# A change to a kernel

A Trainium2 kernel in Tile for eight cores. Each change is traced through the code before it is run; then its result is given, and at the end why.

## The inputs

From the reference program:

~~~python
kernel_name = 'mk_prb_d1_jaxref_r4_92fa31'
~~~

The reference program's inputs, by name, type and shape, before any split over the cores:

~~~text
L0_attn_x: bfloat16 [2, 1024, 512]
L0_attn_Wq: bfloat16 [512, 512]
L0_attn_Wk: bfloat16 [512, 512]
L0_attn_Wv: bfloat16 [512, 512]
L0_attn_Wo: bfloat16 [512, 512]
L0_ffn_router_weight: bfloat16 [8, 512]
L0_ffn_e_score_correction_bias: bfloat16 [8]
L0_ffn_gate_w: bfloat16 [8, 352, 512]
L0_ffn_up_w: bfloat16 [8, 352, 512]
L0_ffn_down_w: bfloat16 [8, 512, 352]
L0_ffn_shared_gate_w: bfloat16 [704, 512]
L0_ffn_shared_up_w: bfloat16 [704, 512]
L0_ffn_shared_down_w: bfloat16 [512, 704]
~~~

## The kernel

This version passes the check below.

~~~python
import concourse.bass as bass
from concourse import masks, mybir
BF = mybir.dt.bfloat16
F32 = mybir.dt.float32
ALU = mybir.AluOpType
ACTF = mybir.ActivationFunctionType
AX = mybir.AxisListType
GROUPS = [list(range(8))]
T = 1024
NT = 8
D = 512
KB = 4
E = 8
IE = 88
IS = 176
FH = E * IE + IS
NF = 7
HD = 32
def input_shard_spec():
    q = ("core_b", "hbm")
    return {
        "L0_attn_x": ("core_a", None, None),
        "L0_attn_Wq": (q, None),
        "L0_attn_Wk": (q, None),
        "L0_attn_Wv": (q, None),
        "L0_attn_Wo": (None, q),
        "L0_ffn_gate_w": (None, q, None),
        "L0_ffn_up_w": (None, q, None),
        "L0_ffn_down_w": (None, None, q),
        "L0_ffn_shared_gate_w": (q, None),
        "L0_ffn_shared_up_w": (q, None),
        "L0_ffn_shared_down_w": (None, q),
    }
def frows(t):
    return min(128, FH - 128 * t)
def kernel(tc, ins, outs):
    nc = tc.nc
    out = outs[0]
    x = ins["L0_attn_x"][0]
    cwD = nc.dram_tensor("cw_bounce", [E, T], BF)
    from contextlib import ExitStack
    with ExitStack() as st:
        cst = st.enter_context(tc.sbuf_pool(name="cst", bufs=1))
        big = st.enter_context(tc.sbuf_pool(name="big", bufs=1))
        wk = st.enter_context(tc.sbuf_pool(name="wk", bufs=3))
        pp = st.enter_context(tc.sbuf_pool(name="pp", bufs=4))
        ps = st.enter_context(tc.psum_pool(name="ps", bufs=1))
        def mm(shape, dt=F32, name="mm"):
            return ps.tile(shape, dt, name=name, tag="mm", bufs=4)
        def sp(shape, name="sp"):
            return ps.tile(shape, F32, name=name, tag="sp", bufs=2)
        xs = big.tile([128, NT, D], BF, name="xs")
        xv = x.rearrange("(t p) f -> p t f", p=128)
        for i in range(4):
            nc.sync.dma_start(out=xs[:, 2 * i:2 * i + 2, :], in_=xv[:, 2 * i:2 * i + 2, :])
        wqkv = big.tile([128, 3, D], BF, name="wqkv")
        for i, n in enumerate(("Wq", "Wk", "Wv")):
            nc.scalar.dma_start(out=wqkv[:, i, :], in_=ins["L0_attn_" + n][:, :])
        rw = cst.tile([E, D], BF, name="rw")
        nc.scalar.dma_start(out=rw[:], in_=ins["L0_ffn_router_weight"][:, :])
        bias_b = cst.tile([128, E], BF, name="bias_b")
        nc.scalar.dma_start(out=bias_b[:], in_=ins["L0_ffn_e_score_correction_bias"][:].partition_broadcast(128))
        def load_rows(name, shname):
            w = big.tile([128, NF, D], BF, name="nat_" + name)
            flat = ins["L0_ffn_" + name][:, :, :].rearrange("e i d -> (e i) d")
            nc.sync.dma_start(out=w[:, 0:5, :], in_=flat[0:640].rearrange("(t p) d -> p t d", p=128))
            nc.sync.dma_start(out=w[0:64, 5, :], in_=flat[640:704])
            sh = ins["L0_ffn_" + shname]
            nc.sync.dma_start(out=w[64:128, 5, :], in_=sh[0:64, :])
            nc.sync.dma_start(out=w[0:112, 6, :], in_=sh[64:176, :])
            return w
        gn = load_rows("gate_w", "shared_gate_w")
        un = load_rows("up_w", "shared_up_w")
        wo = big.tile([128, KB, 128], BF, name="wo")
        nc.sync.dma_start(out=wo[:], in_=ins["L0_attn_Wo"][:, :].rearrange("(b p) f -> p b f", p=128))
        dn = big.tile([128, KB, FH], BF, name="dn")
        dw = ins["L0_ffn_down_w"]
        for b in range(KB):
            nc.sync.dma_start(
                out=dn[:, b, 0:E * IE].rearrange("p (e j) -> p e j", e=E),
                in_=dw[:, 128 * b:128 * b + 128, :].rearrange("e p j -> p e j"))
        nc.sync.dma_start(out=dn[:, :, E * IE:FH],
                          in_=ins["L0_ffn_shared_down_w"][:, :].rearrange("(b p) f -> p b f", p=128))
        ident = cst.tile([128, 128], BF, name="ident")
        masks.make_identity(nc, ident[:])
        mhalf = cst.tile([128, NT], F32, name="mhalf")
        nc.gpsimd.memset(mhalf[:], -0.5)
        gtie = cst.tile([128, NT, 4], F32, name="gtie")
        etie = cst.tile([128, NT, E], F32, name="etie")
        ezer = cst.tile([128, NT, E], F32, name="ezer")
        nc.gpsimd.iota(etie[:], pattern=[[0, NT], [1, E]], base=0, channel_multiplier=0,
                       allow_small_or_imprecise_dtypes=True)
        nc.gpsimd.tensor_scalar(out=gtie[:], in0=etie[:, :, 0:4], scalar1=-2.0 ** -22, scalar2=None, op0=ALU.mult)
        nc.gpsimd.tensor_scalar(out=ezer[:], in0=etie[:], scalar1=-1e-30, scalar2=None, op0=ALU.mult)
        nc.gpsimd.tensor_scalar(out=etie[:], in0=etie[:], scalar1=-2.0 ** -22, scalar2=1.0, op0=ALU.mult, op1=ALU.add)
        ones = cst.tile([128, 32], BF, name="ones")
        nc.vector.memset(ones[:], 1.0)
        neg1 = cst.tile([128, 128], BF, name="neg1")
        nc.vector.memset(neg1[:], -1.0)
        mA = cst.tile([128, 4, 128], BF, name="mA")
        mB = cst.tile([128, 32], BF, name="mB")
        tA = cst.tile([128, 4, 128], BF, name="tA")
        tB = cst.tile([128, 32], BF, name="tB")
        i32 = cst.tile([128, 32], BF, name="i32")
        for tl in (mA, tA):
            nc.gpsimd.memset(tl[:].rearrange("p a b -> p (a b)").bitcast(F32), 0.0)
        nc.gpsimd.memset(mB[:], -30000.0)
        nc.gpsimd.memset(tB[:], -30000.0)
        for g in range(4):
            r = slice(32 * g, 32 * g + 32)
            nc.gpsimd.affine_select(out=mB[r, :], in_=mB[r, :], pattern=[[1, 32]], compare_op=ALU.is_ge,
                                    fill=0.0, base=0, channel_multiplier=-1)
            nc.gpsimd.affine_select(out=tB[r, :], in_=tB[r, :], pattern=[[-1, 32]], compare_op=ALU.is_ge,
                                    fill=0.0, base=0, channel_multiplier=1)
        def build_masks():
            with nc.allow_low_precision("sums of a one and zeros"):
                nc.vector.tensor_reduce(out=i32[:], in_=ident[:].rearrange("p (g c) -> p c g", g=4), axis=AX.X,
                                        op=ALU.add)
            for b in range(4):
                nc.vector.tensor_copy(mA[:, b, 32 * b:32 * b + 31], i32[:, 1:32])
                nc.vector.tensor_copy(tA[:, b, 32 * b + 1:32 * b + 32], i32[:, 0:31])
                if b > 0:
                    nc.vector.tensor_copy(mA[:, b, 0:32 * b], i32[:, 0:1].broadcast_to([128, 32 * b]))
                if b < 3:
                    nc.vector.tensor_copy(tA[:, b, 32 * b + 32:128], i32[:, 31:32].broadcast_to([128, 96 - 32 * b]))
        qT = big.tile([128, T], BF, name="qT")
        kT = big.tile([128, T], BF, name="kT")
        vS = big.tile([128, NT, 128], BF, name="vS")
        mx = big.tile([128, NT, 128], BF, name="mx")
        nc.gpsimd.memset(mx[:].rearrange("p a b -> p (a b)").bitcast(F32), 0.0)
        mT = big.tile([128, T], BF, name="mT")
        order = tc.manual_schedule(engines={mybir.EngineType.PE})
        st.enter_context(order)
        wT = big.tile([128, 3, KB, 128], BF, name="wT")
        woT = big.tile([128, D], BF, name="woT")
        rwT = cst.tile([128, KB, E], BF, name="rwT")
        pt = mm([128, KB, E], BF, "pt")
        for k in range(KB):
            nc.tensor.transpose(pt[:, k, :], rw[:, 128 * k:128 * k + 128], ident[0:E, 0:E])
        nc.scalar.copy(rwT[:], pt[:])
        pt = mm([128, 2, KB, 128], BF, "pt")
        for i in range(2):
            for k in range(KB):
                nc.tensor.transpose(pt[:, i, k, :], wqkv[:, i, 128 * k:128 * k + 128], ident[:])
        nc.scalar.copy(wT[:, 0:2], pt[:])
        pt = mm([128, KB, 128], BF, "pt")
        for k in range(KB):
            nc.tensor.transpose(pt[:, k, :], wqkv[:, 2, 128 * k:128 * k + 128], ident[:])
        nc.scalar.copy(wT[:, 2], pt[:])
        xnT = big.tile([128, KB, T], BF, name="xnT")
        mv = cst.tile([128, NT, 2], F32, name="mv")
        rstd = cst.tile([128, NT], F32, name="rstd")
        lg = sp([128, 2, 512], "lg")[:, 0, 0:NT * E].rearrange("p (t e) -> p t e", e=E)
        def ln_stats(t0):
            for t in (t0, t0 + 1):
                stt = wk.tile([128, 6], F32, name="stt")
                nc.vector.bn_stats(stt[:], xs[:, t, :])
                nc.vector.bn_aggr(mv[:, t, :], stt[:])
            ts = slice(t0, t0 + 2)
            nc.vector.tensor_scalar(out=rstd[:, ts], in0=mv[:, ts, 1], scalar1=1e-5, scalar2=None, op0=ALU.add)
            nc.gpsimd.tensor_tensor(rstd[:, ts], rstd[:, ts], mhalf[:, ts], ALU.pow)
        def ln_tile(t):
            xn = wk.tile([128, D], BF, name="xn")
            nc.vector.tensor_scalar(out=xn[:], in0=xs[:, t, :], scalar1=mv[:, t, 0:1], scalar2=rstd[:, t:t + 1],
                                    op0=ALU.subtract, op1=ALU.mult)
            pt = mm([128, KB, 128], BF, "pt")
            for k in range(KB):
                nc.tensor.transpose(pt[:, k, :], xn[:, 128 * k:128 * k + 128], ident[:])
            nc.scalar.copy(xnT[:, :, 128 * t:128 * t + 128], pt[:])
        def proj_qk(i, n):
            cs = slice(512 * n, 512 * n + 512)
            qp = mm([128, 512], F32, "qp")
            for k in range(KB):
                nc.tensor.matmul(qp[:], lhsT=wT[:, i, k, :], rhs=xnT[:, k, cs], start=(k == 0), stop=(k == KB - 1))
            if i == 0:
                nc.scalar.mul(qT[:, cs], qp[:], HD ** -0.5)
            else:
                nc.vector.tensor_copy(kT[:, cs], qp[:])
        def proj_v(n):
            vp = mm([128, 4, 128], F32, "vp")
            for t in range(4):
                for k in range(KB):
                    nc.tensor.matmul(vp[:, t, :], lhsT=xnT[:, k, 512 * n + 128 * t:512 * n + 128 * t + 128],
                                     rhs=wT[:, 2, k, :], start=(k == 0), stop=(k == KB - 1))
            nc.scalar.copy(vS[:, 4 * n:4 * n + 4, :], vp[:])
        def router(t):
            for k in range(KB):
                nc.tensor.matmul(lg[:, t, :], lhsT=xnT[:, k, 128 * t:128 * t + 128], rhs=rwT[:, k, :],
                                 start=(k == 0), stop=(k == KB - 1))
        for t0 in range(0, NT, 2):
            ln_stats(t0)
            ln_tile(t0)
            ln_tile(t0 + 1)
            if t0 == 4:
                proj_qk(0, 0)
        for t in range(NT):
            router(t)
        proj_qk(1, 0)
        proj_v(0)
        proj_qk(0, 1)
        proj_qk(1, 1)
        proj_v(1)
        build_masks()
        CWB = big.tile([128, NF - 1, T], BF, name="CWB")
        nc.gpsimd.memset(CWB[64:128, 5, :].bitcast(F32), 1.001937866210938)
        R3 = [128, NT, E]
        score = cst.tile(R3, F32, name="score")
        nc.scalar.activation(score[:], lg[:], ACTF.Tanh, scale=0.5)
        nc.vector.tensor_scalar(out=score[:], in0=score[:], scalar1=0.5, scalar2=0.5, op0=ALU.mult, op1=ALU.add)
        sfc = cst.tile(R3, F32, name="sfc")
        nc.vector.tensor_tensor(sfc[:], score[:], bias_b[:].unsqueeze(1).broadcast_to(R3), ALU.add)
        sft = cst.tile(R3, F32, name="sft")
        nc.vector.tensor_tensor(sft[:], sfc[:], etie[:], ALU.mult)
        def top2(v, n, nm):
            sh = [128, NT, n]
            m1 = wk.tile([128, NT], F32, name=nm + "m1")
            nc.vector.tensor_reduce(out=m1[:], in_=v[:], axis=AX.X, op=ALU.max)
            o1 = wk.tile(sh, F32, name=nm + "o1")
            nc.vector.tensor_tensor(o1[:], v[:], m1[:].unsqueeze(2).broadcast_to(sh), ALU.is_equal)
            nc.vector.scalar_tensor_tensor(out=o1[:], in0=o1[:], scalar=-3e38, in1=v[:], op0=ALU.mult, op1=ALU.add)
            m2 = wk.tile([128, NT], F32, name=nm + "m2")
            nc.vector.tensor_reduce(out=m2[:], in_=o1[:], axis=AX.X, op=ALU.max)
            sl = wk.tile(sh, F32, name=nm + "s")
            nc.vector.tensor_tensor(sl[:], v[:], m2[:].unsqueeze(2).broadcast_to(sh), ALU.is_ge)
            return sl
        gsum = cst.tile([128, NT, 4], F32, name="gsum")
        sv = sfc[:].rearrange("p t (g s) -> p t g s", s=2)
        nc.vector.tensor_tensor(gsum[:], sv[:, :, :, 0], sv[:, :, :, 1], ALU.add)
        gab = cst.tile([128, NT, 4], F32, name="gab")
        nc.vector.scalar_tensor_tensor(out=gab[:], in0=gsum[:], scalar=-1.0, in1=gsum[:], op0=ALU.mult, op1=ALU.max)
        nc.vector.tensor_tensor(gab[:], gab[:], gtie[:], ALU.mult)
        nc.vector.tensor_tensor(gsum[:], gsum[:], gab[:], ALU.add)
        gsel = top2(gsum, 4, "g")
        msk = cst.tile(R3, F32, name="msk")
        nc.vector.tensor_tensor(msk[:].rearrange("p t (g s) -> p t g s", s=2),
                                sft[:].rearrange("p t (g s) -> p t g s", s=2),
                                gsel[:].unsqueeze(3).broadcast_to([128, NT, 4, 2]), ALU.mult)
        nc.vector.tensor_tensor(msk[:], msk[:], ezer[:], ALU.add)
        esel = top2(msk, E, "e")
        wsel = cst.tile(R3, F32, name="wsel")
        nc.vector.tensor_tensor(wsel[:], score[:], esel[:], ALU.mult)
        wsum = cst.tile([128, NT], F32, name="wsum")
        nc.vector.tensor_reduce(out=wsum[:], in_=wsel[:], axis=AX.X, op=ALU.add)
        nc.vector.tensor_scalar(out=wsum[:], in0=wsum[:], scalar1=1e-20, scalar2=None, op0=ALU.add)
        wrec = cst.tile([128, NT], F32, name="wrec")
        nc.vector.reciprocal(wrec[:], wsum[:])
        cw = cst.tile([128, E, NT], BF, name="cw")
        nc.vector.scalar_tensor_tensor(out=cw[:].rearrange("p e t -> p t e"), in0=wsel[:], scalar=2.5,
                                       in1=wrec[:].unsqueeze(2).broadcast_to(R3), op0=ALU.mult, op1=ALU.mult)
        def spread_weights():
            pt = mm([64, 128], BF, "ptc")
            nc.tensor.transpose(pt[:], cw[:].rearrange("p e t -> p (e t)"), ident[:])
            cwT = cst.tile([64, 128], BF, name="cwT")
            nc.vector.tensor_copy(cwT[:], pt[:])
            nc.sync.dma_start(out=cwD.rearrange("e (t p) -> (e t) p", p=128), in_=cwT[:])
            for t in range(NF - 1):
                f = 128 * t
                while f < min(128 * t + 128, E * IE):
                    e = f // IE
                    f2 = min((e + 1) * IE, 128 * t + 128)
                    nc.sync.dma_start(out=CWB[f - 128 * t:f2 - 128 * t, t, :],
                                      in_=cwD[e:e + 1, :].broadcast_to([f2 - f, T]))
                    f = f2
        pend = {}
        def row_max(qt, chunks=(0, 1)):
            w = 128 * (qt + 1)
            qs = slice(128 * qt, 128 * qt + 128)
            for ci in chunks:
                c = 512 * ci
                if c >= w:
                    continue
                wc = min(512, w - c)
                diag = c + wc == w
                s = [sp([128, 2, 512], "smax") for _ in range(2)]
                for h in range(4):
                    r = slice(32 * h, 32 * h + 32)
                    nc.tensor.matmul(s[h // 2][:, h % 2, 0:wc], lhsT=qT[r, qs], rhs=kT[r, c:c + wc],
                                     start=True, stop=not diag, tile_position=(32 * h, 0))
                if diag:
                    for b in range(4):
                        for h in range(4):
                            r = slice(32 * h, 32 * h + 32)
                            o = wc - 128 + 32 * b
                            nc.tensor.matmul(s[h // 2][:, h % 2, o:o + 32], lhsT=mA[r, b, :], rhs=mB[r, :],
                                             start=False, stop=b == 3, tile_position=(32 * h, 0))
                if w <= 512:
                    dst = [mx[:, qt, 0:64:32], mx[:, qt, 64:128:32]]
                else:
                    m = wk.tile([128, 4], F32, name="mpart", bufs=4)
                    pend.setdefault(qt, []).append(m)
                    dst = [m[:, 0:2], m[:, 2:4]]
                for a in range(2):
                    nc.vector.tensor_reduce(out=dst[a], in_=s[a][:, :, 0:wc], axis=AX.X, op=ALU.max)
                if len(pend.get(qt, ())) == 2:
                    nc.vector.tensor_tensor(mx[:, qt, 0:128:32], pend[qt][0][:], pend[qt][1][:], ALU.max)
        def max_row(qt):
            pt = mm([128, 128], BF, "ptm")
            nc.tensor.transpose(pt[:], mx[:, qt, :], ident[:])
            nc.vector.tensor_copy(mT[:, 128 * qt:128 * qt + 128], pt[:])
        gT = big.tile([128, KB, FH], BF, name="gT")
        uT = big.tile([128, KB, FH], BF, name="uT")
        dT = big.tile([128, NF + 1, D], BF, name="dT")
        hT = big.tile([128, NF, T], BF, name="hT")
        ev = [0]
        def evac(o, i):
            ev[0] += 1
            if ev[0] % 2:
                nc.vector.tensor_copy(o, i)
            else:
                nc.scalar.copy(o, i)
        def wtrans(dst, src, k):
            pt = mm([128, FH], BF, "ptw")
            for t in range(NF):
                r = frows(t)
                nc.tensor.transpose(pt[:, 128 * t:128 * t + r], src[0:r, t, 128 * k:128 * k + 128], ident[0:r, 0:r])
            evac(dst[:, k, :], pt[:])
        def ffn_up(t, n):
            r = frows(t)
            cs = slice(512 * n, 512 * n + 512)
            g = mm([128, 512], F32, "g")
            for k in range(KB):
                nc.tensor.matmul(g[0:r, :], lhsT=gT[:, k, 128 * t:128 * t + r], rhs=xnT[:, k, cs],
                                 start=(k == 0), stop=(k == KB - 1))
            u = mm([128, 512], F32, "u")
            for k in range(KB):
                nc.tensor.matmul(u[0:r, :], lhsT=uT[:, k, 128 * t:128 * t + r], rhs=xnT[:, k, cs],
                                 start=(k == 0), stop=(k == KB - 1))
            a = wk.tile([128, 512], BF, name="sil", bufs=4)
            nc.scalar.activation(a[0:r, :], g[0:r, :], ACTF.Silu)
            nc.vector.tensor_tensor(hT[0:r, t, cs], a[0:r, :], u[0:r, :], ALU.mult)
            if t < NF - 1:
                nc.gpsimd.tensor_tensor(hT[:, t, cs], hT[:, t, cs], CWB[:, t, cs], ALU.mult)
        def wo_trans():
            pt = mm([128, KB, 128], BF, "pto")
            for b in range(KB):
                nc.tensor.transpose(pt[:, b, :], wo[:, b, :], ident[:])
            evac(woT[:], pt[:].rearrange("p b f -> p (b f)"))
        def dn_trans(t):
            n = min(2, NF - t)
            pt = mm([128, 2, KB, 128], BF, "ptd")
            for i in range(n):
                r = frows(t + i)
                for b in range(KB):
                    nc.tensor.transpose(pt[0:r, i, b, :], dn[:, b, 128 * (t + i):128 * (t + i) + r], ident[:])
            r = frows(t + n - 1)
            evac(dT[0:r, t:t + n, :], pt[0:r, 0:n].rearrange("p i b f -> p i (b f)"))
        for k in range(KB):
            wtrans(gT, gn, k)
            if k == 1:
                spread_weights()
            wtrans(uT, un, k)
            row_max(k)
        for k in range(KB):
            max_row(k)
        mixed = {1: (7, 0), 2: (7, 1), 4: (6, 0), 5: (6, 1), 7: (5, 0), 8: (5, 1), 10: (4, 0), 11: (4, 1)}
        up = [(t, n) for t in range(NF) for n in range(2)]
        for i, (t, n) in enumerate(up):
            ffn_up(t, n)
            if i in mixed:
                qt, c = mixed[i]
                row_max(qt, (c,))
            elif i >= 3 and i % 3 == 0:
                max_row(7 - (i // 3 - 1))
            if i == 3:
                wo_trans()
            if i in (6, 9, 10, 12):
                dn_trans({6: 0, 9: 2, 10: 4, 12: 6}[i])
        ysb = big.tile([128, NT, D], F32, name="ysb")
        pTs, poT, oTs = {}, {}, {}
        def scores_t(blk, jp):
            q0 = 256 * blk
            if jp == 0:
                pTs[blk] = pp.tile([128, blk + 1, 4, 512], BF, name="pT", tag=f"pT{blk}", bufs=1)
            pT = pTs[blk]
            diag = jp == blk
            s = [sp([128, 2, 512], "sT") for _ in range(2)]
            rows = [slice(32 * h, 32 * h + 32) for h in range(4)]
            kj = [slice(256 * jp, 256 * jp + 128), slice(256 * jp + 128, 256 * jp + 256)]
            def o(h, a, b):
                return s[h // 2][:, h % 2, a:b]
            for h in range(4):
                m = mT[32 * h:32 * h + 1, q0:q0 + 256]
                if diag:
                    rhs = m.rearrange("p (a b) -> p a b", a=2).unsqueeze(2).broadcast_to([1, 2, 2, 128])
                    dst = s[h // 2][:, h % 2, :].rearrange("p (a c b) -> p a c b", a=2, c=2)
                else:
                    rhs = m.unsqueeze(1).broadcast_to([1, 2, 256])
                    dst = s[h // 2][:, h % 2, :].rearrange("p (a b) -> p a b", a=2)
                nc.tensor.matmul(dst, lhsT=neg1[32 * h:32 * h + 1, :], rhs=rhs, start=True, stop=False,
                                 tile_position=(32 * h, 0))
            c0 = 128 if diag else 0
            for h in range(4):
                nc.tensor.matmul(o(h, c0, c0 + 256), lhsT=kT[rows[h], kj[0]], rhs=qT[rows[h], q0:q0 + 256],
                                 start=False, stop=False, tile_position=(32 * h, 0))
            for h in range(4):
                nc.tensor.matmul(o(h, c0 + 256, 512), lhsT=kT[rows[h], kj[1]], rhs=qT[rows[h], q0 + c0:q0 + 256],
                                 start=False, stop=not diag, tile_position=(32 * h, 0))
            if diag:
                for off in (128, 384):
                    for b in range(4):
                        for h in range(4):
                            c = off + 32 * b
                            nc.tensor.matmul(o(h, c, c + 32), lhsT=tA[rows[h], b, :], rhs=tB[rows[h], :],
                                             start=False, stop=off == 384 and b == 3, tile_position=(32 * h, 0))
            for a in range(2):
                nc.scalar.activation(pT[:, jp, 2 * a:2 * a + 2, c0:512], s[a][:, :, c0:512], ACTF.Exp)
        def down(tt):
            y = mm([128, D], F32, "y")
            for t in range(NF):
                r = frows(t)
                nc.tensor.matmul(y[:], lhsT=hT[0:r, t, 128 * tt:128 * tt + 128], rhs=dT[0:r, t, :],
                                 start=(t == 0), stop=(t == NF - 1))
            nc.vector.scalar_tensor_tensor(out=ysb[:, tt, :], in0=xs[:, tt, :], scalar=0.25, in1=y[:],
                                           op0=ALU.mult, op1=ALU.add)
        def pv(blk):
            pT = pTs[blk]
            po = mm([128, 512], F32, "po")
            nj = 2 * blk + 2
            for den in range(2):
                for j in range(nj):
                    a = 128 if j == nj - 1 else 0
                    c = 256 * (j % 2) if j < 2 * blk else 128 + 256 * (j % 2)
                    for h in range(4):
                        nc.tensor.matmul(po[32 * h:32 * h + 32, 256 * den + a:256 * den + 256],
                                         lhsT=ones[:] if den else vS[:, j, 32 * h:32 * h + 32],
                                         rhs=pT[:, j // 2, h, c:c + 256 - a],
                                         start=(j == 0), stop=(j == nj - 1), tile_position=(0, 32 * h))
            rc = wk.tile([128, 256], F32, name="rc", bufs=2)
            nc.vector.reciprocal(rc[:], po[:, 256:512])
            oT = wk.tile([128, 256], BF, name="oT", bufs=2)
            nc.vector.tensor_tensor(oT[:], po[:, 0:256], rc[:], ALU.mult)
            oTs[blk] = oT
        def finish(blk):
            ych = wk.tile([128, 2, D], BF, name="ych", bufs=2)
            for half in range(2):
                tt = 2 * blk + half
                y = mm([128, D], F32, "yo")
                nc.tensor.matmul(y[:], lhsT=oTs[blk][:, 128 * half:128 * half + 128], rhs=woT[:], start=True, stop=True)
                nc.vector.tensor_tensor(ych[:, half, :], ysb[:, tt, :], y[:], ALU.add)
            recv = wk.tile([128, 8, 2, 64], BF, name="recv", bufs=2)
            red = wk.tile([128, 2, 2, 64], BF, name="red", bufs=2)
            fin = wk.tile([128, 8, 2, 2, 64], BF, name="fin", bufs=2)
            with tc.collective(replica_groups=GROUPS, shared_outs=[recv[:]], sems=1) as cc:
                inc = cc.remote_dma_broadcast_einops(recv[:], ych[:], remote_sem=cc.sems[0],
                                                     rearrange="R p t (S f) -> S p R t f")
                cc.wait_inc(cc.sems[0], inc, acquire=[recv[:]])
            rv = recv[:].rearrange("p (b r) t f -> p b r t f", b=2)
            t2 = wk.tile([128, 2, 2, 2, 64], F32, name="t2", bufs=2)
            nc.vector.tensor_tensor(t2[:], rv[:, :, 0:2], rv[:, :, 2:4], ALU.add)
            nc.vector.tensor_tensor(red[:], t2[:, :, 0], t2[:, :, 1], ALU.add)
            with tc.collective(replica_groups=GROUPS, shared_outs=[fin[:]], sems=1) as cc:
                inc = cc.remote_dma_broadcast_einops(fin[:], red[:], remote_sem=cc.sems[0],
                                                     repeat="R p b t f -> S p R b t f")
                cc.wait_inc(cc.sems[0], inc, acquire=[fin[:]])
            o2 = wk.tile([128, 2, 2, 8, 64], BF, name="o2", bufs=2)
            nc.vector.tensor_copy(o2[:], fin[:].rearrange("p r b t f -> p b t r f"))
            for b in range(2):
                nc.sync.dma_start(
                    out=out[b, 256 * blk:256 * blk + 256].rearrange("(t p) (r f) -> p t r f", p=128, r=8),
                    in_=o2[:, b])
        rounds = [(b, j) for b in range(3, -1, -1) for j in range(b + 1)]
        ydown = {0: [7], 1: [6], 2: [5], 3: [4], 5: [3], 6: [2], 8: [1], 10: [0]}
        ready = None
        for i in range(len(rounds) + 1):
            if i < len(rounds):
                scores_t(*rounds[i])
            done = rounds[i - 1][0] if i and rounds[i - 1][0] == rounds[i - 1][1] else None
            if done is not None:
                pv(done)
            for tt in ydown.get(i, ()):
                down(tt)
            if ready is not None:
                finish(ready)
            ready = done
        finish(ready)
~~~

## The check

Each version is built for the chip and then run in the instruction-level simulator with its race detector on. The run must end, and the outputs must be finite and agree with the reference within bounds. A version can fail by a data race, a semaphore race, a deadlock, NaN or inf, wrong values, a read of memory that it has not written, or a refusal by the build. The simulator fills memory that was never written with NaN and refuses most reads of bytes that still belong to an earlier tile. Tile gives a tile its slot at its first write; tiles of one tag take their slots in the order in which the code first writes them, while other ready work may be reordered; a deadlock over slots is found when the kernel is built.

## Change 1, to the kernel above

~~~diff
--- before.py
+++ after.py
@@ -85,14 +85,6 @@
         masks.make_identity(nc, ident[:])
         mhalf = cst.tile([128, NT], F32, name="mhalf")
         nc.gpsimd.memset(mhalf[:], -0.5)
-        gtie = cst.tile([128, NT, 4], F32, name="gtie")
-        etie = cst.tile([128, NT, E], F32, name="etie")
-        ezer = cst.tile([128, NT, E], F32, name="ezer")
-        nc.gpsimd.iota(etie[:], pattern=[[0, NT], [1, E]], base=0, channel_multiplier=0,
-                       allow_small_or_imprecise_dtypes=True)
-        nc.gpsimd.tensor_scalar(out=gtie[:], in0=etie[:, :, 0:4], scalar1=-2.0 ** -22, scalar2=None, op0=ALU.mult)
-        nc.gpsimd.tensor_scalar(out=ezer[:], in0=etie[:], scalar1=-1e-30, scalar2=None, op0=ALU.mult)
-        nc.gpsimd.tensor_scalar(out=etie[:], in0=etie[:], scalar1=-2.0 ** -22, scalar2=1.0, op0=ALU.mult, op1=ALU.add)
         ones = cst.tile([128, 32], BF, name="ones")
         nc.vector.memset(ones[:], 1.0)
         neg1 = cst.tile([128, 128], BF, name="neg1")
@@ -102,17 +94,17 @@
         tA = cst.tile([128, 4, 128], BF, name="tA")
         tB = cst.tile([128, 32], BF, name="tB")
         i32 = cst.tile([128, 32], BF, name="i32")
-        for tl in (mA, tA):
-            nc.gpsimd.memset(tl[:].rearrange("p a b -> p (a b)").bitcast(F32), 0.0)
-        nc.gpsimd.memset(mB[:], -30000.0)
-        nc.gpsimd.memset(tB[:], -30000.0)
-        for g in range(4):
-            r = slice(32 * g, 32 * g + 32)
-            nc.gpsimd.affine_select(out=mB[r, :], in_=mB[r, :], pattern=[[1, 32]], compare_op=ALU.is_ge,
-                                    fill=0.0, base=0, channel_multiplier=-1)
-            nc.gpsimd.affine_select(out=tB[r, :], in_=tB[r, :], pattern=[[-1, 32]], compare_op=ALU.is_ge,
-                                    fill=0.0, base=0, channel_multiplier=1)
         def build_masks():
+            for tl in (mA, tA):
+                nc.gpsimd.memset(tl[:].rearrange("p a b -> p (a b)").bitcast(F32), 0.0)
+            nc.gpsimd.memset(mB[:], -30000.0)
+            nc.gpsimd.memset(tB[:], -30000.0)
+            for g in range(4):
+                r = slice(32 * g, 32 * g + 32)
+                nc.gpsimd.affine_select(out=mB[r, :], in_=mB[r, :], pattern=[[1, 32]], compare_op=ALU.is_ge,
+                                        fill=0.0, base=0, channel_multiplier=-1)
+                nc.gpsimd.affine_select(out=tB[r, :], in_=tB[r, :], pattern=[[-1, 32]], compare_op=ALU.is_ge,
+                                        fill=0.0, base=0, channel_multiplier=1)
             with nc.allow_low_precision("sums of a one and zeros"):
                 nc.vector.tensor_reduce(out=i32[:], in_=ident[:].rearrange("p (g c) -> p c g", g=4), axis=AX.X,
                                         op=ALU.add)
@@ -127,13 +119,15 @@
         kT = big.tile([128, T], BF, name="kT")
         vS = big.tile([128, NT, 128], BF, name="vS")
         mx = big.tile([128, NT, 128], BF, name="mx")
-        nc.gpsimd.memset(mx[:].rearrange("p a b -> p (a b)").bitcast(F32), 0.0)
         mT = big.tile([128, T], BF, name="mT")
         order = tc.manual_schedule(engines={mybir.EngineType.PE})
         st.enter_context(order)
         wT = big.tile([128, 3, KB, 128], BF, name="wT")
         woT = big.tile([128, D], BF, name="woT")
         rwT = cst.tile([128, KB, E], BF, name="rwT")
+        pt = mm([128, 128], F32, "warm")
+        for i in range(28):
+            nc.tensor.matmul(pt[:], lhsT=ident[:], rhs=ident[:], start=True, stop=True)
         pt = mm([128, KB, E], BF, "pt")
         for k in range(KB):
             nc.tensor.transpose(pt[:, k, :], rw[:, 128 * k:128 * k + 128], ident[0:E, 0:E])
@@ -195,12 +189,16 @@
                 proj_qk(0, 0)
         for t in range(NT):
             router(t)
-        proj_qk(1, 0)
-        proj_v(0)
-        proj_qk(0, 1)
-        proj_qk(1, 1)
-        proj_v(1)
         build_masks()
+        nc.gpsimd.memset(mx[:].rearrange("p a b -> p (a b)").bitcast(F32), 0.0)
+        gtie = cst.tile([128, NT, 4], F32, name="gtie")
+        etie = cst.tile([128, NT, E], F32, name="etie")
+        ezer = cst.tile([128, NT, E], F32, name="ezer")
+        nc.gpsimd.iota(etie[:], pattern=[[0, NT], [1, E]], base=0, channel_multiplier=0,
+                       allow_small_or_imprecise_dtypes=True)
+        nc.gpsimd.tensor_scalar(out=gtie[:], in0=etie[:, :, 0:4], scalar1=-2.0 ** -22, scalar2=None, op0=ALU.mult)
+        nc.gpsimd.tensor_scalar(out=ezer[:], in0=etie[:], scalar1=-1e-30, scalar2=None, op0=ALU.mult)
+        nc.gpsimd.tensor_scalar(out=etie[:], in0=etie[:], scalar1=-2.0 ** -22, scalar2=1.0, op0=ALU.mult, op1=ALU.add)
         CWB = big.tile([128, NF - 1, T], BF, name="CWB")
         nc.gpsimd.memset(CWB[64:128, 5, :].bitcast(F32), 1.001937866210938)
         R3 = [128, NT, E]
@@ -293,48 +291,39 @@
                     nc.vector.tensor_reduce(out=dst[a], in_=s[a][:, :, 0:wc], axis=AX.X, op=ALU.max)
                 if len(pend.get(qt, ())) == 2:
                     nc.vector.tensor_tensor(mx[:, qt, 0:128:32], pend[qt][0][:], pend[qt][1][:], ALU.max)
-        def max_row(qt):
-            pt = mm([128, 128], BF, "ptm")
-            nc.tensor.transpose(pt[:], mx[:, qt, :], ident[:])
-            nc.vector.tensor_copy(mT[:, 128 * qt:128 * qt + 128], pt[:])
-        gT = big.tile([128, KB, FH], BF, name="gT")
-        uT = big.tile([128, KB, FH], BF, name="uT")
+        def max_rows(q0, q1):
+            pt = mm([128, 2, 128], BF, "ptm")
+            for i, qt in enumerate((q0, q1)):
+                nc.tensor.transpose(pt[:, i, :], mx[:, qt, :], ident[:])
+            nc.vector.tensor_copy(mT[:, 128 * q0:128 * q1 + 128], pt[:].rearrange("p a b -> p (a b)"))
+        guT = big.tile([128, NF, 2, KB, 128], BF, name="guT")
         dT = big.tile([128, NF + 1, D], BF, name="dT")
         hT = big.tile([128, NF, T], BF, name="hT")
-        ev = [0]
-        def evac(o, i):
-            ev[0] += 1
-            if ev[0] % 2:
-                nc.vector.tensor_copy(o, i)
-            else:
-                nc.scalar.copy(o, i)
-        def wtrans(dst, src, k):
-            pt = mm([128, FH], BF, "ptw")
-            for t in range(NF):
-                r = frows(t)
-                nc.tensor.transpose(pt[:, 128 * t:128 * t + r], src[0:r, t, 128 * k:128 * k + 128], ident[0:r, 0:r])
-            evac(dst[:, k, :], pt[:])
+        def wtrans(t):
+            r = frows(t)
+            pt = mm([128, 2, KB, 128], BF, "ptw")
+            for i, w in enumerate((gn, un)):
+                for k in range(KB):
+                    nc.tensor.transpose(pt[:, i, k, 0:r], w[0:r, t, 128 * k:128 * k + 128], ident[0:r, 0:r])
+            nc.scalar.copy(guT[:, t, :, :, 0:r], pt[:, :, :, 0:r])
         def ffn_up(t, n):
             r = frows(t)
             cs = slice(512 * n, 512 * n + 512)
-            g = mm([128, 512], F32, "g")
-            for k in range(KB):
-                nc.tensor.matmul(g[0:r, :], lhsT=gT[:, k, 128 * t:128 * t + r], rhs=xnT[:, k, cs],
-                                 start=(k == 0), stop=(k == KB - 1))
-            u = mm([128, 512], F32, "u")
-            for k in range(KB):
-                nc.tensor.matmul(u[0:r, :], lhsT=uT[:, k, 128 * t:128 * t + r], rhs=xnT[:, k, cs],
-                                 start=(k == 0), stop=(k == KB - 1))
+            gu = []
+            for i in range(2):
+                g = mm([128, 512], F32, "gu")
+                for k in range(KB):
+                    nc.tensor.matmul(g[0:r, :], lhsT=guT[:, t, i, k, 0:r], rhs=xnT[:, k, cs],
+                                     start=(k == 0), stop=(k == KB - 1))
+                gu.append(g)
             a = wk.tile([128, 512], BF, name="sil", bufs=4)
-            nc.scalar.activation(a[0:r, :], g[0:r, :], ACTF.Silu)
-            nc.vector.tensor_tensor(hT[0:r, t, cs], a[0:r, :], u[0:r, :], ALU.mult)
-            if t < NF - 1:
-                nc.gpsimd.tensor_tensor(hT[:, t, cs], hT[:, t, cs], CWB[:, t, cs], ALU.mult)
+            nc.scalar.activation(a[0:r, :], gu[0][0:r, :], ACTF.Silu)
+            nc.vector.tensor_tensor(hT[0:r, t, cs], a[0:r, :], gu[1][0:r, :], ALU.mult)
         def wo_trans():
             pt = mm([128, KB, 128], BF, "pto")
             for b in range(KB):
                 nc.tensor.transpose(pt[:, b, :], wo[:, b, :], ident[:])
-            evac(woT[:], pt[:].rearrange("p b f -> p (b f)"))
+            nc.scalar.copy(woT[:], pt[:].rearrange("p b f -> p (b f)"))
         def dn_trans(t):
             n = min(2, NF - t)
             pt = mm([128, 2, KB, 128], BF, "ptd")
@@ -343,28 +332,31 @@
                 for b in range(KB):
                     nc.tensor.transpose(pt[0:r, i, b, :], dn[:, b, 128 * (t + i):128 * (t + i) + r], ident[:])
             r = frows(t + n - 1)
-            evac(dT[0:r, t:t + n, :], pt[0:r, 0:n].rearrange("p i b f -> p i (b f)"))
-        for k in range(KB):
-            wtrans(gT, gn, k)
-            if k == 1:
-                spread_weights()
-            wtrans(uT, un, k)
-            row_max(k)
-        for k in range(KB):
-            max_row(k)
-        mixed = {1: (7, 0), 2: (7, 1), 4: (6, 0), 5: (6, 1), 7: (5, 0), 8: (5, 1), 10: (4, 0), 11: (4, 1)}
+            nc.scalar.copy(dT[0:r, t:t + n, :], pt[0:r, 0:n].rearrange("p i b f -> p i (b f)"))
+        wtrans(0)
+        proj_qk(1, 0)
+        proj_qk(0, 1)
+        proj_qk(1, 1)
+        chunks = [(7, 0), (7, 1), (6, 0), (6, 1), (5, 0), (5, 1), (4, 0), (4, 1), (3, 0), (2, 0), (1, 0), (0, 0)]
+        extra = {0: lambda: proj_v(0), 2: lambda: proj_v(1), 3: spread_weights, 5: lambda: max_rows(6, 7), 6: wo_trans,
+                 7: lambda: dn_trans(0), 8: lambda: dn_trans(2), 9: lambda: max_rows(4, 5), 10: lambda: dn_trans(4),
+                 11: lambda: dn_trans(6), 12: lambda: max_rows(2, 3)}
         up = [(t, n) for t in range(NF) for n in range(2)]
+        unweighted = []
         for i, (t, n) in enumerate(up):
             ffn_up(t, n)
-            if i in mixed:
-                qt, c = mixed[i]
-                row_max(qt, (c,))
-            elif i >= 3 and i % 3 == 0:
-                max_row(7 - (i // 3 - 1))
-            if i == 3:
-                wo_trans()
-            if i in (6, 9, 10, 12):
-                dn_trans({6: 0, 9: 2, 10: 4, 12: 6}[i])
+            if t < NF - 1:
+                unweighted.append((t, slice(512 * n, 512 * n + 512)))
+            if n == 0 and t + 1 < NF:
+                wtrans(t + 1)
+            if i < len(chunks):
+                row_max(chunks[i][0], (chunks[i][1],))
+            if i in extra:
+                extra[i]()
+            if i >= 3:
+                for tw, cs in unweighted:
+                    nc.gpsimd.tensor_tensor(hT[:, tw, cs], hT[:, tw, cs], CWB[:, tw, cs], ALU.mult)
+                unweighted = []
         ysb = big.tile([128, NT, D], F32, name="ysb")
         pTs, poT, oTs = {}, {}, {}
         def scores_t(blk, jp):
@@ -416,7 +408,7 @@
             pT = pTs[blk]
             po = mm([128, 512], F32, "po")
             nj = 2 * blk + 2
-            for den in range(2):
+            for den in (1, 0):
                 for j in range(nj):
                     a = 128 if j == nj - 1 else 0
                     c = 256 * (j % 2) if j < 2 * blk else 128 + 256 * (j % 2)
@@ -426,10 +418,13 @@
                                          rhs=pT[:, j // 2, h, c:c + 256 - a],
                                          start=(j == 0), stop=(j == nj - 1), tile_position=(0, 32 * h))
             rc = wk.tile([128, 256], F32, name="rc", bufs=2)
-            nc.vector.reciprocal(rc[:], po[:, 256:512])
             oT = wk.tile([128, 256], BF, name="oT", bufs=2)
-            nc.vector.tensor_tensor(oT[:], po[:, 0:256], rc[:], ALU.mult)
+            for half in range(2):
+                hs = slice(128 * half, 128 * half + 128)
+                nc.vector.reciprocal(rc[:, hs], po[:, 256 + 128 * half:384 + 128 * half])
+                nc.vector.tensor_tensor(oT[:, hs], po[:, hs], rc[:, hs], ALU.mult)
             oTs[blk] = oT
+        recvs, fins = {}, {}
         def finish(blk):
             ych = wk.tile([128, 2, D], BF, name="ych", bufs=2)
             for half in range(2):
@@ -437,14 +432,15 @@
                 y = mm([128, D], F32, "yo")
                 nc.tensor.matmul(y[:], lhsT=oTs[blk][:, 128 * half:128 * half + 128], rhs=woT[:], start=True, stop=True)
                 nc.vector.tensor_tensor(ych[:, half, :], ysb[:, tt, :], y[:], ALU.add)
-            recv = wk.tile([128, 8, 2, 64], BF, name="recv", bufs=2)
-            red = wk.tile([128, 2, 2, 64], BF, name="red", bufs=2)
-            fin = wk.tile([128, 8, 2, 2, 64], BF, name="fin", bufs=2)
+            recv = recvs[blk] = wk.tile([128, 8, 2, 64], BF, name="recv", bufs=2)
             with tc.collective(replica_groups=GROUPS, shared_outs=[recv[:]], sems=1) as cc:
                 inc = cc.remote_dma_broadcast_einops(recv[:], ych[:], remote_sem=cc.sems[0],
                                                      rearrange="R p t (S f) -> S p R t f")
                 cc.wait_inc(cc.sems[0], inc, acquire=[recv[:]])
-            rv = recv[:].rearrange("p (b r) t f -> p b r t f", b=2)
+        def reduce(blk):
+            red = wk.tile([128, 2, 2, 64], BF, name="red", bufs=2)
+            fin = fins[blk] = wk.tile([128, 8, 2, 2, 64], BF, name="fin", bufs=2)
+            rv = recvs[blk][:].rearrange("p (b r) t f -> p b r t f", b=2)
             t2 = wk.tile([128, 2, 2, 2, 64], F32, name="t2", bufs=2)
             nc.vector.tensor_tensor(t2[:], rv[:, :, 0:2], rv[:, :, 2:4], ALU.add)
             nc.vector.tensor_tensor(red[:], t2[:, :, 0], t2[:, :, 1], ALU.add)
@@ -452,24 +448,30 @@
                 inc = cc.remote_dma_broadcast_einops(fin[:], red[:], remote_sem=cc.sems[0],
                                                      repeat="R p b t f -> S p R b t f")
                 cc.wait_inc(cc.sems[0], inc, acquire=[fin[:]])
+        def store(blk):
             o2 = wk.tile([128, 2, 2, 8, 64], BF, name="o2", bufs=2)
-            nc.vector.tensor_copy(o2[:], fin[:].rearrange("p r b t f -> p b t r f"))
+            nc.vector.tensor_copy(o2[:], fins[blk][:].rearrange("p r b t f -> p b t r f"))
             for b in range(2):
-                nc.sync.dma_start(
+                (nc.sync, nc.scalar)[b].dma_start(
                     out=out[b, 256 * blk:256 * blk + 256].rearrange("(t p) (r f) -> p t r f", p=128, r=8),
                     in_=o2[:, b])
+        st.enter_context(tc.manual_schedule(engines={mybir.EngineType.PE, mybir.EngineType.DVE}))
         rounds = [(b, j) for b in range(3, -1, -1) for j in range(b + 1)]
-        ydown = {0: [7], 1: [6], 2: [5], 3: [4], 5: [3], 6: [2], 8: [1], 10: [0]}
-        ready = None
-        for i in range(len(rounds) + 1):
+        ydown = {0: [7], 1: [6], 2: [5], 3: [4], 5: [3], 6: [2], 8: [1], 9: [0]}
+        todo = []
+        for i in range(len(rounds) + 4):
+            now, todo = todo, []
             if i < len(rounds):
                 scores_t(*rounds[i])
-            done = rounds[i - 1][0] if i and rounds[i - 1][0] == rounds[i - 1][1] else None
-            if done is not None:
-                pv(done)
+            if i == 0:
+                max_rows(0, 1)
+            if 0 < i <= len(rounds) and rounds[i - 1][0] == rounds[i - 1][1]:
+                pv(rounds[i - 1][0])
+                todo.append((finish, rounds[i - 1][0]))
             for tt in ydown.get(i, ()):
                 down(tt)
-            if ready is not None:
-                finish(ready)
-            ready = done
-        finish(ready)
+            for f, blk in now:
+                f(blk)
+                nxt = {finish: reduce, reduce: store}.get(f)
+                if nxt:
+                    todo.append((nxt, blk))
~~~

### Trace

1. The diff, hunk by hunk.
- Tie constants `gtie`, `etie`, `ezer` move from setup to after `build_masks()`.
- GpSimd fills of `mA`, `tA`, `mB`, `tB` move into `build_masks`, and the `mx` memset moves after it.
- 28 `warm` matmuls go into an `mm` slot.
- Most of `proj_qk`/`proj_v` moves later, among the `ffn_up` trips.
- `max_row` becomes `max_rows` (pairs). `gT`/`uT` become `guT`, and `wtrans` works per `t`.
- `evac` becomes a ScalarE copy. The `CWB` multiply is deferred through `unweighted`.
- The up loop gets new `chunks` and `extra` tables.
- `pv` runs `den` as (1, 0), with halved reciprocal and multiply.
- `finish` splits into `finish`/`reduce`/`store`. One store DMA goes to `nc.scalar`. A nested manual schedule adds DVE. The tail loop uses `todo`.

2. Moved constants. `etie` is first read by `sft`, `gtie` by `gab`, `ezer` by `msk`, all after the new place. `mhalf`, needed by `ln_stats`, stays in setup. The mask fills precede the VectorE copies into `mA` and `tA` inside `build_masks`, which is called before any `row_max`. `mx` is zeroed before the first `row_max` writes columns 0, 32, 64, 96, so `max_rows` transposes fully written rows.

3. Warm matmuls. `pt` is [128, 128] F32, 512 bytes in one bank. Both operands are `ident`, bf16, filled earlier by `make_identity`. Each has `start=True`, which clears bits and overwrites, and nothing accumulates. No reader exists, so the slot frees after the last write.

4. PSUM total. `mm` holds 4 slots and the largest tile is `[128, 2, KB, 128]` BF: 2·4·128·2 = 2048 bytes, one bank. `sp` is 4096 bytes times 2, four banks. The sum is eight, as before.

5. SBUF total, since only 256 bytes are added but the kernel is full. `guT` is 7·2·4·128·2 = 14336, against 14080 for `gT` and `uT`.
- `big`: xs 8192, wqkv 3072, gn+un 14336, wo 1024, dn 7040, five 2048-byte tiles 10240, wT 3072, woT 1024, xnT 8192, CWB 12288, guT 14336, dT 8192, hT 14336, ysb 16384: 121728.
- `pp`: 4096·(1+2+3+4) = 40960.
- `cst`, padded to 32: 6688.
- `wk`: stt 96, xn 3072, the top2 tiles 2592, mpart 128, sil 4096, rc 2048, oT 1024, ych 4096, recv 4096, red 1024, fin 8192, t2 4096, o2 8192: 42752.

The sum is 212128. The top2 part needs a recheck: "g" 96+384+96+384 = 960, "e" 96+768+96+768 = 1728, together 2688.

6. Corrected, `wk` is 42848 and the total 212224. The Trainium skill's SBUF page gives 224 KiB less 16 KiB of descriptor scratch, about 208 KiB. The margin is about 600 bytes, so it fits by this count.

7. `wtrans`. For t = 0, r = 128: eight transposes fill `pt`, and ScalarE copies to `guT[:, 0]`. For t = 6, r = 880 − 768 = 112: inputs are `w[0:112, 6, ...]`, which `load_rows` fills; outputs are columns 0:112, and the copy reads only `0:r`. `ffn_up(6, n)` uses `guT[:, 6, i, k, 0:112]`, so no unwritten column is read. `wtrans(t + 1)` runs at i = 2t, before `ffn_up(t + 1, 0)` at i = 2t + 2. At i = 10 it makes t = 6.

8. Projections. `row_max(7, (0,))` at i = 0 reads `qT[r, 896:1024]` and `kT[r, 0:512]`. `proj_qk(1, 0)`, `(0, 1)` and `(1, 1)` come before the loop, and `(0, 0)` inside the LN loop after tiles 0 to 3. `vS` is filled at i = 0 and i = 2 and first read by `pv(3)`.

9. Is `CWB` read before `spread_weights`? At i = 0, 1, 2 only appends occur. At i = 3 the fourth entry is appended, `extra[3]` writes `cwD` and `CWB`, then the four multiplies are traced. Rows 64:128 of t = 5 keep the memset of ones; 704 − 640 = 64 matches. Later trips flush one entry each; (5, 1) flushes at i = 11. t = 6 is the shared expert and never needs weights. The multiply precedes every `down` in program order, so Tile's tracking makes `down` wait.

10. Row maxima. Chunks: (7,0), (7,1) at i = 0, 1; (6,·) at 2, 3; (5,·) at 4, 5; (4,·) at 6, 7; then 3, 2, 1, 0 at 8 to 11. `max_rows(6, 7)` at 5, `(4, 5)` at 9 and `(2, 3)` at 12 each follow their last chunk. `max_rows(0, 1)` comes after `scores_t(3, 0)`, which reads only `mT` 768:1024; block 0 reads `mT` 0:256 at i = 9. Slice `128 * q0:128 * q1 + 128` is 256 wide, matching `pt`. Each pair of `mpart` tiles is consumed before four newer ones are needed.

11. Could PE program order deadlock on `mm` slots? `ffn_up` writes two `gu` tiles; their readers are Silu and a multiply that need nothing later on PE. `wtrans`, `proj_v` and `dn_trans` are drained by ScalarE alone. `spread_weights` waits for `cw`, whose chain starts at `lg`, complete before the loop. `lg` holds one `sp` slot until the tanh, which needs no later PE work, so the first `row_max` gets its second slot.

12. `pv` with `den` 1 first. The second group's `start=True` clears written-bits of the whole bank in that quadrant, not data, as the Trainium skill's PSUM page says. The denominator group has ended at j = nj − 1, so 256:512 survive. In the numerator, j = 0 has a = 0 and covers all 256 columns. Could the reciprocal read the bank while numerator matmuls write it? It is traced after them, and Tile serializes two engines on one bank of a tensor. Halves 256:384, 384:512 pair with 0:128, 128:256.

13. Tail by hand. Blocks end at rounds 3, 6, 8, 9, so `pv` runs at i = 4, 7, 9, 10. `finish`: 5, 8, 10, 11; `reduce`: 6, 9, 11, 12; `store`: 7, 10, 12, 13. `range(14)` reaches 13, so all four stores are emitted. `down` for tiles (7,6), (5,4), (3,2), (1,0) ends by i = 1, 3, 6, 9, before each `finish`.

14. Slots with `bufs=2`. `recv(1)` at 10 reuses `recv(3)`, read at 6; `recv(0)` at 11 reuses `recv(2)`, read at 9. `fin(1)` at 11 reuses `fin(3)`, stored at 7; `fin(0)` at 12 reuses `fin(2)`, stored at 10. `oT(0)` at 10 follows `finish(2)` at 8. Every reuse needs only an earlier DVE or PE instruction in the fixed orders, so those orders add no cycle.

15. Collectives. Each still waits in its own context with `acquire` before its tile is read, and every core runs the same order, now with blocks 1 and 0 sending `recv` before `fin(1)`. `recv(0)` does not depend on `fin(1)`. The semaphore bookkeeping behind `tc.collective` is left out and not guessed at. The ScalarE store waits on `o2`; it writes a batch slice disjoint from the sync store.

16. Nothing found breaks order or initialisation. The riskiest new access is the deferred `CWB` multiply, closed by `if i >= 3:` standing after `extra[i]()`. The residual doubts are the SBUF margin of about 600 bytes and the nested schedule. The forecast is a pass.

Verdict before the run: it passes the check (chance of passing: 82 in 100).

### Result

The version passed the check.

## Why change 1 passed

A near version read memory that it had not written, or went out of bounds:

~~~text
concourse.bass_interp.WorkerFailure: Worker process crashed during simulation: 1 (exit code 1), 2 (exit code 1), 3 (exit code 1), 4 (exit code 1), 5 (exit code 1), 6 (exit code 1), 7 (exit code 1), 8 (exit code 1)
Worker 1 raised RuntimeError: Attempt to read data for sbuf tensor CWB_390 (id: 53) accessed memory that's uninitialized
(The other workers' errors are in this exception's `raised`, and on stderr.)
~~~

From that version to this one:

~~~diff
--- before.py
+++ after.py
@@ -320,6 +320,4 @@
             nc.scalar.activation(a[0:r, :], gu[0][0:r, :], ACTF.Silu)
             nc.vector.tensor_tensor(hT[0:r, t, cs], a[0:r, :], gu[1][0:r, :], ALU.mult)
-            if t < NF - 1:
-                nc.gpsimd.tensor_tensor(hT[:, t, cs], hT[:, t, cs], CWB[:, t, cs], ALU.mult)
         def wo_trans():
             pt = mm([128, KB, 128], BF, "pto")
@@ -345,6 +343,9 @@
                  11: lambda: dn_trans(6), 12: lambda: max_rows(2, 3)}
         up = [(t, n) for t in range(NF) for n in range(2)]
+        unweighted = []
         for i, (t, n) in enumerate(up):
             ffn_up(t, n)
+            if t < NF - 1:
+                unweighted.append((t, slice(512 * n, 512 * n + 512)))
             if n == 0 and t + 1 < NF:
                 wtrans(t + 1)
@@ -353,4 +354,8 @@
             if i in extra:
                 extra[i]()
+            if i >= 3:
+                for tw, cs in unweighted:
+                    nc.gpsimd.tensor_tensor(hT[:, tw, cs], hT[:, tw, cs], CWB[:, tw, cs], ALU.mult)
+                unweighted = []
         ysb = big.tile([128, NT, D], F32, name="ysb")
         pTs, poT, oTs = {}, {}, {}
~~~

The easiest place to break was the order of `CWB`. Change 1 moves `spread_weights` from before the up loop into `extra[3]`, while the `hT` slices made from trip 0 on need those weights.

Until `spread_weights` runs, the only write to `CWB` is `nc.gpsimd.memset(CWB[64:128, 5, :]...)`. Tile orders accesses as the code traces them, so a read traced ahead of the writing DMAs is not made to wait for them.

The near version had the multiply inside `ffn_up`. Trips 0 to 3 therefore read `CWB[:, 0, ...]` and `CWB[:, 1, ...]` before `extra[3]()` in trip 3. Its message names `CWB_390` as uninitialized. It does not name the reader, which is likely the trip 0 multiply.

The printed version appends the pairs to `unweighted` and flushes them under `if i >= 3:`, which stands after `extra[i]()`. Trip 3 thus writes `CWB` and then multiplies four entries; trips 4 to 11 multiply one each. Every `hT` slice with `t < NF - 1` is weighted before the first `down` is traced; the slices of t = 6, the shared expert, take no weights.

The passing kernel before the change was protected by `if k == 1: spread_weights()`, ahead of all `ffn_up` calls. The deciding rule, no read of unwritten bytes, comes from the check and the message.

On a chip. No chip run of this version is shown, and a pass in the simulator leaves that open.

The trace in hindsight. The forecast was right. Step 9 decided it.

Step 1, "Most of `proj_qk`/`proj_v` moves later, among the `ffn_up` trips", is false: three of the five moved calls stand before the loop and two are in `extra`. Step 2, "`etie` is first read by `sft`", is false: the `tensor_scalar` calls that make `gtie` and `ezer` read it first; they moved with the `iota` and still follow it, so the order holds. Step 5's "2592", "42752" and "212128" are false; step 6 rightly gives 2688, 42848 and 212224.

Step 14, "Every reuse needs only an earlier DVE or PE instruction", is false: `ych` and `red` slots also wait on broadcasts that read them, `o2` on store DMAs, and peers push into `recv` and `fin`. Step 15, "Each still waits in its own context", is false: `wait_inc` only declares the count, and later accesses of the acquired tile wait.

Step 15 left the collective bookkeeping open. The result settles, for build and simulator, the space margin, the nested schedule and that bookkeeping.

To carry over. When a producer moves into a later trip of an unrolled loop, list every consumer traced in the earlier trips and in that same trip before the producer, and check that each is deferred past it.
